# A change to a kernel

A Trainium2 kernel in raw Bass. Each change is traced through the code before it is run; then its result is given, and at the end why.

## The inputs

From the reference program:

~~~python
kernel_name = 'mk_flamingo_gated_d2_seqx_r2_78be30'
~~~

The reference program's inputs, by name, type and shape:

~~~text
x: float32 [8, 100, 512]
ctx_1024: float32 [8, 722, 512]
g_xattn: float32 [2]
g_ffn: float32 [2]
L0_xattn_wq_w: float32 [512, 512]
L0_xattn_wk_w: float32 [512, 512]
L0_xattn_wv_w: float32 [512, 512]
L0_xattn_dense_w: float32 [512, 512]
L0_xattn_wq_b: float32 [512]
L0_xattn_wk_b: float32 [512]
L0_xattn_wv_b: float32 [512]
L0_xattn_dense_b: float32 [512]
L0_ffn_w_gate: float32 [2048, 512]
L0_ffn_w_up: float32 [2048, 512]
L0_ffn_w_down: float32 [512, 2048]
L1_xattn_Wq: float32 [512, 512]
L1_xattn_bq: float32 [512]
L1_xattn_Wk: float32 [512, 512]
L1_xattn_bk: float32 [512]
L1_xattn_Wv: float32 [512, 512]
L1_xattn_bv: float32 [512]
L1_xattn_Wo: float32 [512, 512]
L1_xattn_bo: float32 [512]
L1_xattn_w1: float32 [64, 3]
L1_xattn_b1: float32 [64]
L1_xattn_w2: float32 [64, 64]
L1_xattn_b2: float32 [64]
L1_xattn_w3: float32 [1, 64]
L1_xattn_b3: float32 [1]
L1_ffn_gate_w: float32 [8, 512]
L1_ffn_w_gate: float32 [8, 2048, 512]
L1_ffn_w_up: float32 [8, 2048, 512]
L1_ffn_w_down: float32 [8, 512, 2048]
~~~

## The kernel

This version passes the check below. Parts that the changes do not touch are left out, as marked.

~~~python
from contextlib import ExitStack
import concourse.bass as bass
from concourse import mybir
F32 = mybir.dt.float32
F32R = mybir.dt.float32r
BF16 = mybir.dt.bfloat16
ALU = mybir.AluOpType
ACT = mybir.ActivationFunctionType
AX = mybir.AxisListType.X
P = 128
NB, NQ, D = 8, 100, 512
NK = 722
NH, DH = 16, 32
DC = D // P
# ... lines 15 to 21 left out
BANK = 512
INNER = 2048
NE = 8
CAP = NQ // NE * 2
SLOTS = NB * CAP
# ... lines 27 to 30 left out
FREE = 1
# ... lines 32 to 40 left out
class Mem:
# ... lines 42 to 48 left out
    def sb(self, name, shape, dt=F32):
        return self.ctx.enter_context(self.nc.sbuf_tensor(f"{self.tag}_{name}", shape, dt))
    def ps(self, name, shape, dt=F32):
        return self.ctx.enter_context(self.nc.psum_tensor(f"{self.tag}_{name}", shape, dt))
    def sem(self, name):
        self.sems.append(self.nc.alloc_semaphore(f"{self.tag}_{name}"))
        return self.sems[-1]
class Chain:
    def __init__(self, eng, sem):
        self.eng, self.sem, self.n, self.base = eng, sem, 0, 0
# ... lines 59 to 65 left out
        self.before, self.n, self.base = self.n, 0, 0
# ... lines 67 to 98 left out
def attention_stage(nc, S, layer, ctx_dram, wq, bq, wk, bk, wv, bv, wo, bo, mlp=None, following=()):
    L1 = mlp is not None
    tag = f"at{layer}"
    with ExitStack() as ctx:
        m = Mem(nc, ctx, tag)
        sb, ps, sem = m.sb, m.ps, m.sem
# ... lines 105 to 124 left out
        w_nat = [S.place(n) for n in range(3)]
        q_room = S.room[:, n_w:n_w + n_q]
        xnT = S.room[:, n_w + n_q:n_w + 3 * n_q].rearrange("p (c n) -> p c n", c=DC)
        at = 0 if L1 else n_w + n_q
# ... lines 129 to 151 left out
        tb = ps("tb", [P, 2, BANK])
        ob = ps("ob", [P, BANK])
        mb = ps("mb", [P, BANK])
        w_in = list(S.loads)
        wo_in = w_in[0] + 16
        S.loads[0] += 16
        whigh_ready, wT_ready, wT_copied, wT_mm = (sem(n) for n in ("whigh_ready", "wT_ready", "wT_copied", "wT_mm"))
        small_in, ctx_in, dve_own = (sem(n) for n in ("small_in", "ctx_in", "dve_own"))
        var_ready, std_ready, pre_done = (sem(n) for n in ("var_ready", "std_ready", "pre_done"))
        xn_ready, xnT_mm, xnT_ready, q_mm, q_out = (sem(n) for n in ("xn_ready", "xnT_mm", "xnT_ready", "q_mm", "q_out"))
        front_mm, high_done, front_out = (sem(n) for n in ("front_mm", "high_done", "front_out"))
        q_stored, q_in, pads_done, bias_added = (sem(n) for n in ("q_stored", "q_in", "pads_done", "bias_added"))
        qhigh_done, qm_ready = sem("qhigh_done"), sem("qm_ready")
        v_mm, v_act, v_dve = (sem(n) for n in ("v_mm", "v_act", "v_dve"))
        score_mm, max_ready, exp_done = (sem(n) for n in ("score_mm", "max_ready", "exp_done"))
        rd_ready, rdT_mm, rdT_ready, rdR_mm = (sem(n) for n in ("rd_ready", "rdT_mm", "rdT_ready", "rdR_mm"))
        pT_mm0, pT_mm1, pT_act, pT_dve = (sem(n) for n in ("pT_mm0", "pT_mm1", "pT_act", "pT_dve"))
        pv_mm, ot_ready, y_mm, x_done, group_own, rows_own = (sem(n) for n in ("pv_mm", "ot_ready", "y_mm", "x_done", "group_own", "rows_own"))
        if L1:
            first_exp, square_act, square_dve, score_out, stat_ready, h1_mm, h1_act, h2_mm, h2_act, t_mm, clip_ready, inv_ready, ratio_ready = (
                sem(n) for n in ("first_exp", "square_act", "square_dve", "score_out", "stat_ready", "h1_mm", "h1_act", "h2_mm", "h2_act", "t_mm", "clip_ready",
                                 "inv_ready", "ratio_ready"))
            w2_mm = sem("w2_mm")
# ... lines 175 to 193 left out
        with nc.Block() as block:
            @block.sync
            def _(sp):
# ... lines 197 to 212 left out
                sp.dma_start(w_nat[0], square(wo)).then_inc(S.room_in[0], 16)
# ... lines 214 to 218 left out
                def load_queries(b):
                    sp.dma_start(QT[:].rearrange("p c q -> p (c q)"), q_dram[bass.ds(b, 1)].rearrange("a p n -> p (a n)")).then_inc(q_in, 16)
# ... lines 221 to 232 left out
            def _(pe):
                pe.sem_inc(pT_mm1, FREE)
                pe.sem_inc(pv_mm, FREE)
                pe.sem_inc(xnT_mm, 2 * FREE)
                def transpose_weights(n):
                    pe.wait_ge(S.room_in[n % 3], w_in[n] if n < 3 else wo_in)
# ... lines 239 to 257 left out
                if L1:
                    pe.wait_ge(small_in, 16 * NSMALL)
                    nc.tensor.transpose(mb[0:DM, 0:DM], w2_nat[:], S.ident[0:DM, 0:DM]).then_inc(w2_mm, 1)
# ... lines 261 to 299 left out
                def batch(b, final):
# ... lines 301 to 349 left out
                    def transpose_rdenom():
                        pe.wait_ge(rd_ready, b + 1)
                        nc.tensor.transpose(mb[0:NH, 0:NQ], rdenom[0:NQ, :], S.ident[0:NQ, 0:NQ]).then_inc(rdT_mm, 1)
# ... lines 353 to 375 left out
                    else:
# ... lines 377 to 390 left out
                        nc.tensor.matmul(mb[0:P, 0:NH], w3_all[:], hid2[:], start=True, stop=True).then_inc(t_mm, 1)
# ... lines 392 to 405 left out
                    last.then_inc(y_mm, 1)
# ... lines 407 to 417 left out
            def _(act):
                act.sem_inc(pT_act, FREE)
                act.sem_inc(xnT_ready, FREE)
                if L1:
                    act.sem_inc(square_act, FREE)
                    act.sem_inc(square_dve, FREE)
                def weights_out(n, wT):
                    for i in range(DC):
                        act.wait_ge(wT_mm, DC * n + i + 1)
                        nc.scalar.copy(wT[:, i, :], wide[:, i, :]).then_inc(wT_copied if n in (0, 3) else whigh_ready, 1)
# ... lines 428 to 430 left out
                with act.Fori(0, NB // 2) as b2:
                    for r in range(2):
                        act.wait_ge(xnT_mm, 2 * FREE + b2 * 2 + r + 1)
                        nc.scalar.copy(xnT.rearrange("p c (b r q) -> p b r c q", r=2, q=NQ)[:, bass.ds(b2, 1), r],
                                       tb[:, r, 0:DC * NQ].rearrange("p (a c q) -> p a c q", a=1, c=DC)).then_inc(xnT_ready, 1)
# ... lines 436 to 438 left out
                def front(b, g, first=False):
                    act.wait_ge(front_mm, b * NF + g + 1)
                    bank = wide[:, g % 4, :]
                    if g == 0 and first:
                        act.wait_ge(pads_done, 1)
                    if g < KC:
                        nc.scalar.copy(ctxT[:, 0, :, g * P:g * P + sizes[g]],
                                       bank.rearrange("p (c k) -> p c k", c=DC)[:, :, 0:sizes[g]]).then_inc(high_done, 1)
# ... lines 447 to 450 left out
                def batch(b, final):
# ... lines 452 to 455 left out
                    def values_out(j):
                        act.wait_ge(v_mm, b * KC + j + 1)
                        nc.scalar.copy(V[0:sizes[j], j, :], tb[0:sizes[j], j % 2, :]).then_inc(v_act, 1)
# ... lines 459 to 478 left out
                    else:
# ... lines 480 to 501 left out
                        AHEAD = 3
# ... lines 503 to 516 left out
            def _(pool):
# ... lines 518 to 530 left out
                nc.gpsimd.affine_select(out=head_rows[:], in_=head_rows[:], compare_op=ALU.is_ge, fill=0.0, base=0,
                                        pattern=[[1, D]], channel_multiplier=-DH).then_inc(rows_own, 1)
                pool.wait_ge(rows_own, 2)
                nc.gpsimd.affine_select(out=head_rows[:], in_=head_rows[:], compare_op=ALU.is_ge, fill=0.0, base=DH - 1,
                                        pattern=[[-1, D]], channel_multiplier=DH).then_inc(rows_own, 1)
                pool.wait_ge(xn_ready, NB)
                pool.wait_ge(pre_done, 1)
                nc.gpsimd.tensor_tensor(S.X[0:NQ], S.X[0:NQ], bias_o[0:NQ, :].unsqueeze(1).broadcast_to([NQ, NB, D]), ALU.add).then_inc(bias_added, 1)
            @block.vector
            def _(dve):
                dve.sem_inc(pT_dve, FREE)
                dve.sem_inc(x_done, FREE)
# ... lines 543 to 549 left out
                nc.vector.tensor_scalar(std[0:NQ, :], mean_var[0:NQ, :, 1], LN_EPS, None, ALU.add).then_inc(var_ready, 1)
                dve.wait_ge(std_ready, 1)
                link(nc.vector.reciprocal(rstd[0:NQ, :], std[0:NQ, :]))
                with dve.Fori(0, NB // 2) as b2:
                    for r in range(2):
                        b = b2 * 2 + r
                        dve.wait_ge(xnT_mm, b2 * 2 + r + 1)
                        nc.vector.tensor_scalar(xn[0:NQ, r, :].unsqueeze(1), one(S.X[0:NQ], b), one(mean_var[0:NQ], b)[:, :, 0:1].rearrange("p a c -> p (a c)"),
                                                one(rstd[0:NQ], b), ALU.subtract, ALU.mult).then_inc(xn_ready, 1)
                def weights_out(n, w):
                    for i in range(DC):
                        dve.wait_ge(whigh_ready, DC * (n - 1) + i + 1)
                        nc.vector.tensor_tensor(w[:, 1, i, :], wide[:, i, :], w[:, 0, i, :].bitcast(F32), ALU.subtract).then_inc(wT_ready, 1)
# ... lines 563 to 565 left out
                for g in range(QG):
                    half, o = g // DC, g % DC
                    dve.wait_ge(q_mm, g + 1)
                    nc.vector.tensor_scalar(Q_half[half][:, :, o, :], wide[:, g % 4, 0:QB * NQ].rearrange("p (b q) -> p b q", b=QB),
                                            scale, bias_q[:, o:o + 1], ALU.mult, ALU.add).then_inc(q_out, 1)
# ... lines 571 to 583 left out
                def front(b, g):
                    dve.wait_ge(high_done, b * NF + g + 1)
                    bank = wide[:, g % 4, :]
                    if g < KC:
                        k = slice(g * P, g * P + sizes[g])
                        nc.vector.tensor_tensor(ctxT[:, 1, :, k], bank.rearrange("p (c k) -> p c k", c=DC)[:, :, 0:sizes[g]],
                                                ctxT[:, 0, :, k].bitcast(F32), ALU.subtract).then_inc(front_out, 1)
                    else:
                        o, half = (g - KC) // 2, (g - KC) % 2
                        k = slice(half * KHALF, (half + 1) * KHALF)
                        nc.vector.scalar_tensor_tensor(out=KT[:, 1, o, k], in0=bank[:, 0:KHALF], scalar=bias_k[:, o:o + 1],
                                                       in1=KT[:, 0, o, k].bitcast(F32), op0=ALU.add, op1=ALU.subtract).then_inc(front_out, 1)
                        r = g - KC - 1
                        if 0 <= r < HPC:
                            if r == 0:
                                dve.wait_ge(q_in, 16 * b + 16)
                            nc.vector.tensor_scalar(Qm[:, 0, :, r, :], QT[:], group[:, r:r + 1], None, ALU.mult).then_inc(qhigh_done, 1)
# ... lines 601 to 605 left out
                def batch(b, final):
# ... lines 607 to 610 left out
                    def values_out(j):
                        dve.wait_ge(v_mm, b * KC + j + 1)
                        nc.vector.tensor_copy(V[0:sizes[j], j, :], tb[0:sizes[j], j % 2, :]).then_inc(v_dve, 1)
# ... lines 614 to 646 left out
                    else:
# ... lines 648 to 651 left out
                        for h in range(NH + 1):
                            if h < NH:
                                dve.wait_ge(score_mm, b * NH + h + 1)
                                nc.vector.tensor_scalar(scores[0:NQ, h, :].rearrange("p (s k) -> p s k", s=2),
                                                        wide[0:NQ, 2 * (h % 2):2 * (h % 2) + 2, 0:KHALF], 0.0, -3.0e38,
                                                        ALU.add, ALU.max, accum_out=maxs[0:NQ, h:h + 1]).then_inc(score_out, 1)
                            if h >= 1:
                                dve.wait_ge(score_out, b * NH + h)
                                nc.vector.tensor_scalar(neg_max[0:NQ, h - 1:h], maxs[0:NQ, h - 1:h], -1.0, None, ALU.mult).then_inc(max_ready, 1)
# ... lines 661 to 675 left out
                        nc.vector.tensor_scalar(varr[0:NQ, :], sqsum[0:NQ, :], -1.0 / NK, 1.0 / (NK - 1), ALU.add, ALU.mult).then_inc(stat_ready, 1)
                        values_out(KC - 1)
                        next_front(-3)
                        dve.wait_ge(t_mm, b + 1)
# ... lines 680 to 684 left out
                        nc.vector.tensor_tensor(bias2[0:NQ, :], neg_max[0:NQ, :], ratio[0:NQ, :], ALU.mult).then_inc(ratio_ready, 1)
# ... lines 686 to 695 left out
                    nc.vector.tensor_tensor(OT[:], OT[:], bias_v[:].unsqueeze(2).broadcast_to([P, DC, NQ]), ALU.add).then_inc(ot_ready, 1)
# ... lines 697 to 701 left out
                    dve.wait_ge(y_mm, b + 1)
                    dve.wait_ge(bias_added, 1)
                    xb = one(S.X[0:NQ], b)
                    nc.vector.scalar_tensor_tensor(out=xb, in0=ob[0:NQ, :].unsqueeze(1), scalar=S.tanh_g[0:NQ, layer:layer + 1], in1=xb,
                                                   op0=ALU.mult, op1=ALU.add).then_inc(x_done, 1)
# ... lines 707 to 717 left out
                per = 3 + (3 + 3 + 2 if L1 else 0)
# ... lines 719 to 732 left out
def start_state(nc, ctx):
    S = State()
    m = Mem(nc, ctx, "all")
    S.X = m.sb("x", [P, NB, D])
    S.ident = m.sb("ident", [P, P])
    S.identb = m.sb("identb", [P, P], BF16)
    S.ones = m.sb("ones", [P, P])
    S.room = m.sb("room", [P, NH * NK])
    S.room_in = [m.sem(f"room_in{n}") for n in range(3)]
    S.loads = [0, 0, 0]
    S.tanh_g = m.sb("tanh_g", [P, 4])
    return S
def quantised_stage(nc, S, w_gate, w_up, w_down, following):
    with ExitStack() as ctx:
        m = Mem(nc, ctx, "ffn0")
        sb, ps, sem = m.sb, m.ps, m.sem
        RB = INNER // P
# ... lines 750 to 764 left out
        sg, hid, hz = sb("sg", [P, 2, BANK]), sb("hid", [P, INNER]), sb("hz", [P, INNER])
# ... lines 766 to 774 left out
        w_in = [[sem(f"w_in{n}_{k}") if n or k == 3 else None for k in range(4)] for n in range(3)]
        (abs_done, part_sum, sum_mm, tern_ready, wT_mm, wT_act, wT_dve, dve_own, var_ready, std_ready) = (sem(n) for n in (
            "abs_done", "part_sum", "sum_mm", "tern_ready", "wT_mm", "wT_act", "wT_dve", "dve_own", "var_ready", "std_ready"))
        (xq_ready, xqT_mm, xqT_ready, gu_mm, silu_done, h_part, hq_ready, hqT_mm, hqT_out, y_mm, x_done, step_ready) = (sem(n) for n in (
            "xq_ready", "xqT_mm", "xqT_ready", "gu_mm", "silu_done", "h_part", "hq_ready", "hqT_mm", "hqT_out", "y_mm",
            "x_done", "step_ready"))
        NT = RB * D // (2 * BANK)
# ... lines 782 to 786 left out
        with nc.Block() as block:
            @block.sync
            def _(sp):
                sp.dma_start(S.place(3), square(w_gate[3 * D:4 * D])).then_inc(w_in[0][3], 16)
                for k in range(4):
                    sp.dma_start(w_f[1][:, k * PIECE:(k + 1) * PIECE].rearrange("p (o i) -> p o i", i=D),
                                 square(w_up[k * D:(k + 1) * D])).then_inc(w_in[1][k], 16)
                for k in range(4):
                    sp.wait_ge(tern_ready, k + 1)
                    sp.dma_start(w_f[2][:, k * PIECE:(k + 1) * PIECE], w_down[k * P:(k + 1) * P]).then_inc(w_in[2][k], 16)
# ... lines 797 to 799 left out
            def _(pe):
# ... lines 801 to 804 left out
                for n in range(3):
# ... lines 806 to 808 left out
                    for k in range(NT):
                        count = NT * n + k
                        if n == 2 and k >= 2:
                            pe.wait_ge(wT_act if k % 2 == 0 else wT_dve, (2 * NT if k % 2 == 0 else 0) + k // 2)
                        elif count >= 2:
                            pe.wait_ge(wT_act, count - 1)
# ... lines 815 to 823 left out
                pe.wait_ge(wT_act, 2 * NT + NT // 2)
                pe.wait_ge(wT_dve, NT // 2)
# ... lines 826 to 839 left out
                def down(b):
# ... lines 841 to 852 left out
                    last.then_inc(y_mm, 1)
# ... lines 854 to 859 left out
            def _(act):
                act.sem_inc(hqT_out, FREE)
                def weights_out(n, k):
                    act.wait_ge(wT_mm, NT * n + k + 1)
                    nc.scalar.copy(matrix_part(n, k), tbank[k % 2][:]).then_inc(wT_act, 1)
                for n in range(3):
                    for k in range(4):
                        if n == 0 and k < 3:
                            act.wait_ge(S.room_in[k], gate_in[k])
                        else:
                            act.wait_ge(w_in[n][k], 16)
# ... lines 871 to 882 left out
                def hidden(b):
                    act.wait_ge(xqT_mm, b + 1)
                    nc.scalar.copy(xqT[:], tbank[0][:, 0:DC * P].rearrange("p (c k) -> p c k", c=DC)[:, :, 0:NQ]).then_inc(xqT_ready, 1)
                    act.wait_ge(step_ready, b + 1)
                    for n in range(NPC):
                        act.wait_ge(gu_mm, b * NPC + n + 1)
                        act.wait_ge(h_part, FREE + b * NPC + max(n - 1, 0))
                        nc.scalar.activation(sg[0:NQ, n % 2, :], gu[0:NQ, 2 * (n % 2), :], ACT.Silu, scale=gu_step[0:NQ, 0:1]).then_inc(silu_done, 1)
                def down(b):
                    for half in range(2):
                        act.wait_ge(hqT_mm, 2 * b + half + 1)
                        if half == 0:
                            act.wait_ge(y_mm, FREE + b)
                        nc.scalar.copy(hqT[:, 8 * half:8 * half + 8, :], tbank[half][:, 0:8 * NQ].rearrange("p (k q) -> p k q", k=8)).then_inc(hqT_out, 1)
# ... lines 897 to 902 left out
            def _(dve):
                dve.sem_inc(x_done, FREE)
                dve.sem_inc(y_mm, FREE)
                dve.sem_inc(h_part, FREE)
                link = Chain(dve, dve_own)
                def weights_out(n, k):
                    dve.wait_ge(wT_mm, NT * n + k + 1)
                    nc.vector.tensor_copy(matrix_part(n, k), tbank[k % 2][:]).then_inc(wT_dve, 1)
# ... lines 911 to 916 left out
                nc.vector.tensor_scalar(std[0:NQ, :], mean_var[0:NQ, :, 1], LN_EPS, None, ALU.add).then_inc(var_ready, 1)
# ... lines 918 to 921 left out
                def quantise_rows(b):
# ... lines 923 to 928 left out
                    nc.vector.tensor_scalar(xq[0:NQ, :], xn[0:NQ, :], -ROUND, None, ALU.add).then_inc(xq_ready, 1)
                    nc.vector.tensor_scalar(gu_step[0:NQ, :], w_step[0:NQ, 0:2], x_step[0:NQ, :], None, ALU.mult).then_inc(step_ready, 1)
                def hidden_part(b, n):
                    dve.wait_ge(step_ready, b + 1)
                    dve.wait_ge(silu_done, b * NPC + n + 1)
                    nc.vector.scalar_tensor_tensor(out=hid[0:NQ, n * BANK:(n + 1) * BANK], in0=gu[0:NQ, 2 * (n % 2) + 1, :],
                                                   scalar=gu_step[0:NQ, 1:2], in1=sg[0:NQ, n % 2, :], op0=ALU.mult, op1=ALU.mult).then_inc(h_part, 1)
                def batch(b, left):
# ... lines 937 to 944 left out
                    nc.vector.tensor_scalar(hq[0:NQ, :], hz[0:NQ, :], -ROUND, None, ALU.add).then_inc(hq_ready, 1)
# ... lines 946 to 952 left out
                    dve.wait_ge(y_mm, FREE + b + 1)
                    xb = one(S.X[0:NQ], b)
                    nc.vector.scalar_tensor_tensor(out=xb, in0=ob[0:NQ, :].unsqueeze(1), scalar=y_step[0:NQ, :], in1=xb,
                                                   op0=ALU.mult, op1=ALU.add).then_inc(x_done, 1)
                for n in range(3):
                    dve.wait_ge(abs_done, 4 * (n + 1))
                    nc.vector.tensor_reduce(abs_sum[:, n:n + 1], abs_part[:, n, :], axis=AX, op=ALU.add).then_inc(part_sum, 1)
# ... lines 960 to 962 left out
                    for k in range(4):
# ... lines 964 to 966 left out
                        if n >= 2 and k == 0:
                            dve.wait_ge(wT_mm, NT * (n - 1))
                        nc.vector.tensor_scalar(tern[:, n % 2, k * PIECE:(k + 1) * PIECE], r, -ROUND, None, ALU.add).then_inc(tern_ready, 1)
# ... lines 970 to 981 left out
                per = 6 + 6
# ... lines 983 to 988 left out
def mixture_stages(nc, S, gate_w, w_gate, w_up, w_down, out):
    with ExitStack() as ctx:
        m = Mem(nc, ctx, "moe")
        xinT = m.sb("xinT", [P, DC, NE, NB, CAP])
        scatter = m.sb("scatter", [2 * HALF, NB, 2, NQ])
        W = ExpertWeights(m, S, w_gate, w_up, w_down)
        routing_stage(nc, S, gate_w, xinT, scatter, W)
        yT = m.sb("yT", [P, DC, NB, NE, CAP])
# ... lines 997 to 999 left out
IB = INNER // P
LOAD = 4
NL = 3 * IB // LOAD
NSLOT = 6
class ExpertWeights:
    def __init__(self, m, S, w_gate, w_up, w_down):
        self.w_gate, self.w_up, self.w_down = w_gate, w_up, w_down
        size = LOAD * D
        self.places = [S.room[:, n * size:(n + 1) * size] for n in range(NSLOT - 1)] + [m.sb("w_last", [P, size])[:]]
        self.w_in = [m.sem(f"w_in{i}") for i in range(NSLOT)]
    def down_source(self, row):
        return self.w_down.rearrange("e (o p) i -> p (e o) i", p=P)[:, bass.ds(row, 1), :]
    def load(self, sp, e, n, row=None):
        if n < 2 * IB // LOAD:
            w, k = (self.w_gate, self.w_up)[n % 2], LOAD
            src = w[bass.ds(e, 1)].rearrange("a (o p) i -> p (a o) i", p=P)[:, (n // 2) * LOAD:(n // 2 + 1) * LOAD, :]
        else:
            src, k = self.down_source(e * DC + n - 2 * IB // LOAD if row is None else row), 1
        sp.dma_start(self.places[n % NSLOT].rearrange("p (o i) -> p o i", o=k), src).then_inc(self.w_in[n % NSLOT], 16)
def routing_stage(nc, S, gate_w, xinT, scatter, W):
    PAIRS = NB * NE
    with ExitStack() as ctx:
        m = Mem(nc, ctx, "route")
        sb, ps, sem = m.sb, m.ps, m.sem
        gw, gwT = sb("gw", [NE, D]), sb("gwT", [P, DC, NE])
        stats, mean_var = sb("stats", [P, NB, 6]), sb("mean_var", [P, NB, 2])
        std, rstd = sb("std", [P, NB]), sb("rstd", [P, NB])
        xs = sb("xs", [P, 2, D])
        xT = sb("xT", [P, 2, DC, NQ])
        logits = sb("logits", [P, NB, NE])
# ... lines 1030 to 1037 left out
        onehot = sb("onehot", [P, NB, NE * CAP])
        gated = sb("gated", [P, NB, NE * CAP])
        hot_b, gated_b = sb("hot_b", [P, 2, NE * CAP]), sb("gated_b", [P, 2, NE * CAP])
        tb = ps("tb", [P, 2, BANK])
        lb, rb, gb0 = (ps(n, [P, BANK]) for n in ("lb", "rb", "gb"))
        gb = [gb0, rb]
        xb_ps = [ps("xb_ps", [P, 2, BANK]), tb]
        (gw_in, gwT_mm, gwT_ready, xs_ready, xT_mm, xT_ready, logit_mm, logit_out, sub_done, exp_done, aff_ready, affT_mm,
         mask_ready, mask_mm, mask_out, rank_mm, hot_ready, batch_ready, gather_mm, gather_dve, gather_act, gatedT_mm, gatedT_out, dve_own,
         pool_own, var_ready, std_ready) = (sem(n) for n in (
# ... lines 1048 to 1050 left out
        with nc.Block() as block:
            @block.sync
            def _(sp):
                sp.dma_start(gw[:], gate_w).then_inc(gw_in, 16)
                for n in range(NSLOT):
                    W.load(sp, 0, n)
# ... lines 1057 to 1065 left out
            def _(pe):
                pe.sem_inc(gatedT_mm, 2 * FREE)
                pe.wait_ge(gw_in, 16)
                for c in range(DC):
                    last = nc.tensor.transpose(rb[:, c * NE:(c + 1) * NE], gw[:, c * P:(c + 1) * P], S.ident[0:NE, 0:NE])
                last.then_inc(gwT_mm, 1)
                pe.wait_ge(gwT_ready, 1)
                with pe.Fori(0, NB // 2) as b2:
                    for r in range(2):
                        pe.wait_ge(xs_ready, b2 * 2 + r + 1)
                        for c in range(DC):
                            last = nc.tensor.transpose(tb[:, r, c * NQ:(c + 1) * NQ], xs[0:NQ, r, c * P:(c + 1) * P], S.ident[0:NQ, 0:NQ])
                        last.then_inc(xT_mm, 1)
                    pe.wait_ge(logit_out, FREE + b2)
                    for r in range(2):
                        pe.wait_ge(xT_ready, b2 * 2 + r + 1)
                        for c in range(DC):
                            last = nc.tensor.matmul(lb[0:NQ, r * NE:(r + 1) * NE], xT[:, r, c, :], gwT[:, c, :], start=(c == 0), stop=(c == DC - 1))
                    last.then_inc(logit_mm, 1)
                pe.wait_ge(aff_ready, 1)
                nc.tensor.transpose(rb[0:PAIRS, 0:NQ], aff[0:NQ, :], S.ident[0:NQ, 0:NQ]).then_inc(affT_mm, 1)
                pe.wait_ge(mask_ready, 1)
                nc.tensor.transpose(lb[0:NQ, 0:PAIRS], maskT[:], S.ident[0:PAIRS, 0:PAIRS]).then_inc(mask_mm, 1)
# ... lines 1089 to 1091 left out
                with pe.Fori(0, NB // 2) as b2:
                    for r in range(2):
# ... lines 1094 to 1097 left out
                        for c in range(DC):
                            last = nc.tensor.matmul(xb_ps[r][:, c // 2, (c % 2) * NE * CAP:(c % 2 + 1) * NE * CAP], xs[0:NQ, r, c * P:(c + 1) * P],
# ... lines 1100 to 1102 left out
                        for h in range(2):
                            last = nc.tensor.transpose(gb[r][0:2 * HALF, h * NQ:(h + 1) * NQ],
                                                       gated_b[0:NQ, r, h * 2 * HALF:(h + 1) * 2 * HALF], S.ident[0:NQ, 0:NQ])
                        last.then_inc(gatedT_mm, 1)
            def gather_half(copy, b, r, half):
                for c in (2 * half, 2 * half + 1):
                    last = copy(xinT[:, c, :, bass.ds(b, 1), :],
                                xb_ps[r][:, half, (c % 2) * NE * CAP:(c % 2 + 1) * NE * CAP].rearrange("p (e a s) -> p e a s", e=NE, a=1))
                return last
            @block.scalar
            def _(act):
                act.sem_inc(gatedT_out, 2 * FREE)
                act.sem_inc(gather_act, 2 * FREE)
                act.wait_ge(var_ready, 1)
                nc.scalar.activation(std[0:NQ, :], std[0:NQ, :], ACT.Sqrt).then_inc(std_ready, 1)
                with act.Fori(0, NB // 2) as b2:
                    for r in range(2):
                        act.wait_ge(xT_mm, b2 * 2 + r + 1)
                        nc.scalar.copy(xT[:, r], tb[:, r, 0:DC * NQ].rearrange("p (c q) -> p c q", c=DC)).then_inc(xT_ready, 1)
                act.wait_ge(sub_done, 1)
                nc.scalar.activation(logits[0:NQ], logits[0:NQ], ACT.Exp).then_inc(exp_done, 1)
                with act.Fori(0, NB // 2) as b2:
                    for r in range(2):
                        b = b2 * 2 + r
                        act.wait_ge(gather_mm, b + 1)
                        gather_half(nc.scalar.copy, b, r, 1).then_inc(gather_act, 1)
                        act.wait_ge(gatedT_mm, 2 * FREE + b + 1)
                        nc.scalar.copy(one(scatter[:], b), gb[r][0:2 * HALF, 0:2 * NQ].rearrange("p (a h q) -> p a h q", a=1, h=2)).then_inc(gatedT_out, 1)
            @block.vector
            def _(dve):
                dve.sem_inc(logit_out, FREE)
                dve.sem_inc(gather_dve, 2 * FREE)
                link = Chain(dve, dve_own)
                dve.wait_ge(gwT_mm, 1)
                nc.vector.tensor_copy(gwT[:], rb[:, 0:DC * NE].rearrange("p (c e) -> p c e", c=DC)).then_inc(gwT_ready, 1)
# ... lines 1138 to 1142 left out
                link(last)
                nc.vector.tensor_scalar(std[0:NQ, :], mean_var[0:NQ, :, 1], LN_EPS, None, ALU.add).then_inc(var_ready, 1)
                dve.wait_ge(std_ready, 1)
                link(nc.vector.reciprocal(rstd[0:NQ, :], std[0:NQ, :]))
                def normalise(b, r):
                    return nc.vector.tensor_scalar(xs[0:NQ, r, :].unsqueeze(1), one(S.X[0:NQ], b),
                                                   one(mean_var[0:NQ], b)[:, :, 0:1].rearrange("p a c -> p (a c)"),
                                                   one(rstd[0:NQ], b), ALU.subtract, ALU.mult)
                with dve.Fori(0, NB // 2) as b2:
                    for r in range(2):
                        normalise(b2 * 2 + r, r).then_inc(xs_ready, 1)
                    dve.wait_ge(logit_mm, b2 + 1)
                    nc.vector.tensor_copy(logits[0:NQ, bass.ds(b2 * 2, 2), :], lb[0:NQ, 0:2 * NE].rearrange("p (r e) -> p r e", r=2)).then_inc(logit_out, 1)
                dve.wait_ge(logit_out, FREE + NB // 2)
                link(nc.vector.tensor_reduce(top[0:NQ, :], logits[0:NQ], axis=AX, op=ALU.max))
                nc.vector.tensor_tensor(logits[0:NQ], logits[0:NQ], top[0:NQ, :].unsqueeze(2).broadcast_to([NQ, NB, NE]),
                                        ALU.subtract).then_inc(sub_done, 1)
                dve.wait_ge(exp_done, 1)
                link(nc.vector.tensor_reduce(total[0:NQ, :], logits[0:NQ], axis=AX, op=ALU.add))
                link(nc.vector.reciprocal(total[0:NQ, :], total[0:NQ, :]))
                nc.vector.tensor_tensor(aff[0:NQ, :].rearrange("p (b e) -> p b e", b=NB), logits[0:NQ],
                                        total[0:NQ, :].unsqueeze(2).broadcast_to([NQ, NB, NE]), ALU.mult).then_inc(aff_ready, 1)
                dve.wait_ge(affT_mm, 1)
                nc.vector.tensor_copy(affT[:], rb[0:PAIRS, 0:NQ])
                link(nc.vector.tensor_copy(work[:], rb[0:PAIRS, 0:NQ]))
                for k in range(CAP // 8):
                    link(nc.vector.max(best[:, k, :], work[:]))
                    link(nc.vector.match_replace(work[:], best[:, k, :], work[:], -1.0))
                nc.vector.tensor_scalar(maskT[:], work[:], 0.0, None, ALU.is_lt).then_inc(mask_ready, 1)
                dve.wait_ge(mask_mm, 1)
                nc.vector.tensor_copy(mask[0:NQ, :], lb[0:NQ, 0:PAIRS]).then_inc(mask_out, 1)
                dve.wait_ge(rank_mm, 1)
                dve.wait_ge(mask_out, 1)
                link(nc.vector.tensor_tensor(rank[0:NQ, :], rb[0:NQ, 0:PAIRS], mask[0:NQ, :], ALU.mult))
                hot = onehot[0:NQ].rearrange("p b (e s) -> p (b e) s", e=NE)
                link(nc.vector.tensor_tensor(hot, rank[0:NQ, :].unsqueeze(2).broadcast_to([NQ, PAIRS, CAP]),
                                             slot[0:NQ, :].unsqueeze(1).broadcast_to([NQ, PAIRS, CAP]), ALU.is_equal))
                link(nc.vector.tensor_tensor(gated[0:NQ].rearrange("p b (e s) -> p (b e) s", e=NE), hot,
                                             aff[0:NQ, :].unsqueeze(2).broadcast_to([NQ, PAIRS, CAP]), ALU.mult))
                with dve.Fori(0, NB // 2) as b2:
                    for r in range(2):
                        b = b2 * 2 + r
                        dve.wait_ge(gatedT_mm, b + 1)
                        normalise(b, r)
                        nc.vector.tensor_copy(hot_b[0:NQ, r, :].unsqueeze(1), one(onehot[0:NQ], b))
                        nc.vector.tensor_copy(gated_b[0:NQ, r, :].unsqueeze(1), one(gated[0:NQ], b)).then_inc(batch_ready, 1)
                    for r in range(2):
                        b = b2 * 2 + r
# ... lines 1191 to 1215 stand in the diff
            @block.sync
            def _(sp):
                with sp.Fori(0, NE - 1) as e:
                    down_rows = [sp.snap(e * DC + d) for d in range(DC)]
                    for n in range(NSLOT, NL + NSLOT):
                        sp.wait_ge(t_mm, e * NGRP + last_group(n - NSLOT) + 1)
                        if 2 * IB // LOAD <= n < NL:
                            W.load(sp, e, n, down_rows[n - 2 * IB // LOAD])
                        elif n < NL:
                            W.load(sp, e, n)
                        else:
                            W.load(sp, e + 1, n - NL)
                for n in range(NSLOT, NL):
                    sp.wait_ge(t_mm, (NE - 1) * NGRP + last_group(n - NSLOT) + 1)
# ... lines 1230 to 1320 stand in the diff
        sb, ps, sem = m.sb, m.ps, m.sem
        K = 2 * HALF
        y_b = sb("y_b", [P, 2, DC, 2 * K])
        scat_b = sb("scat_b", [K, 2, 2, NQ])
        y_nat = sb("y_nat", [K, 2, 2, D])
        res = sb("res", [P, 2, D])
        tb = ps("tb", [P, 2, 2, BANK])
        ob = ps("ob", [P, 2, BANK])
        batch_ready, yT_mm, y_act, y_dve, o_mm, res_ready = (sem(n) for n in ("batch_ready", "yT_mm", "y_act", "y_dve", "o_mm", "res_ready"))
        out_done = [sem("out_done0"), sem("out_done1")]
        with nc.Block() as block:
            @block.vector
            def _(dve):
                dve.sem_inc(res_ready, 2 * FREE)
                with dve.Fori(0, NB // 2) as b2:
                    for r in range(2):
                        b = b2 * 2 + r
                        nc.vector.tensor_copy(y_b[:, r].rearrange("p c (a n) -> p c a n", a=1),
                                              yT[:, :, bass.ds(b, 1)].rearrange("p c a e s -> p c a (e s)"))
                        nc.vector.tensor_copy(scat_b[:, r].unsqueeze(1), one(scatter[:], b)).then_inc(batch_ready, 1)
                    for r in range(2):
                        dve.wait_ge(yT_mm, b2 * 4 + 2 * r + 2)
                        nc.vector.tensor_copy(y_nat[:, r, 1, :], tb[0:K, r, 1, :]).then_inc(y_dve, 1)
                    for r in range(2):
                        b = b2 * 2 + r
                        dve.wait_ge(o_mm, b + 1)
                        dve.wait_ge(out_done[r], 16 * FREE + b2 * 16)
                        nc.vector.scalar_tensor_tensor(out=res[0:NQ, r, :].unsqueeze(1), in0=ob[0:NQ, r, :].unsqueeze(1), scalar=S.tanh_g[0:NQ, 3:4],
                                                       in1=one(S.X[0:NQ], b), op0=ALU.mult, op1=ALU.add).then_inc(res_ready, 1)
            @block.scalar
            def _(act):
                act.sem_inc(out_done[0], 16 * FREE)
                act.sem_inc(out_done[1], 16 * FREE)
                with act.Fori(0, NB // 2) as b2:
                    for r in range(2):
                        act.wait_ge(yT_mm, b2 * 4 + 2 * r + 1)
                        nc.scalar.copy(y_nat[:, r, 0, :], tb[0:K, r, 0, :]).then_inc(y_act, 1)
                    for r in range(2):
                        act.wait_ge(res_ready, 2 * FREE + b2 * 2 + r + 1)
                        act.dma_start(out[bass.ds(b2 * 2 + r, 1)].rearrange("a q d -> q (a d)"), res[0:NQ, r, :]).then_inc(out_done[r], 16)
                act.wait_ge(out_done[0], 16 * FREE + 16 * (NB // 2))
                act.wait_ge(out_done[1], 16 * FREE + 16 * (NB // 2))
            @block.tensor
            def _(pe):
                with pe.Fori(0, NB // 2) as b2:
                    for r in range(2):
                        b = b2 * 2 + r
                        pe.wait_ge(batch_ready, b + 1)
                        for h in range(2):
                            for c in range(DC):
                                last = nc.tensor.transpose(tb[0:K, r, h, c * P:(c + 1) * P], y_b[:, r, c, h * K:(h + 1) * K], S.ident[:])
# ... lines 1372 to 1379 left out
def flamingo(nc, x, ctx_1024, g_xattn, g_ffn, a0, f0, a1, mlp, f1, out):
    with ExitStack() as ctx:
        S = start_state(nc, ctx)
        weights = lambda a: [square(w) for w in (a[0], a[2], a[4])]
        setup_stage(nc, S, x, g_xattn, g_ffn, weights(a0))
        attention_stage(nc, S, 0, ctx_1024, *a0, following=[square(f0[0][n * D:(n + 1) * D]) for n in range(3)])
# ... lines 1386 to 1393 left out
def kernel(**inputs):
# ... lines 1395 to 1404 left out
    out = nc.dram_tensor("out_0_dram", (NB, NQ, D), F32, kind="ExternalOutput").ap()
# ... lines 1406 to 1408 left out
~~~

## The check

Each version is built for the chip and then run in the instruction-level simulator with its race detector on. The run must end, and the outputs must be finite and agree with the reference within bounds. A version can fail by a data race, a semaphore race, a deadlock, NaN or inf, wrong values, a read of memory that it has not written, or a refusal by the build. The simulator fills memory that was never written with NaN and refuses most reads of bytes that still belong to an earlier tile. The race detector takes semaphore waits and drains, with what follows from them, as order. Queue order serves between TensorE's matmuls and transposes, except in the row-tile case below; on another engine it does not order a compute instruction's write after an earlier compute instruction's read, whatever the distance. It also counts as data races, when nothing orders them, two engines on one PSUM bank and 32-partition quadrant, reads included; two matmuls from different row tiles of one tiling mode into one bank and quadrant; and two Pool instructions in which different Q7 cores both read or both write the same 16 partitions, the cores being counted from each operand's start partition. A wait on an engine's compute instruction covers its earlier compute instructions. Most reads of SBUF or PSUM bytes last written under another tensor's name are refused, padding included.

## Change 1, to the kernel above

~~~diff
--- before.py
+++ after.py
@@ -1191,25 +1191,29 @@
                         dve.wait_ge(gather_mm, b + 1)
                         gather_half(nc.vector.tensor_copy, b, r, 0).then_inc(gather_dve, 1)
 def experts_stage(nc, S, W, xinT, yT):
-    NU = IB + IB // 2
-    NGRP = 2 * NU
+    NGU = 2 * IB
+    NGRP = NGU + DC * IB // 4
+    AHEAD = 2
+    NT, NHB, NW = 3, 3, 4
     with ExitStack() as ctx:
         m = Mem(nc, ctx, "exp")
         sb, ps, sem = m.sb, m.ps, m.sem
         w_nat = W.places
-        wT = sb("wT", [P, 4, BANK])
-        xe = sb("xe", [P, DC, SLOTS])
-        sg = sb("sg", [P, 2, SLOTS])
-        hT = sb("hT", [P, IB, SLOTS])
-        tb = ps("tb", [P, 4, BANK])
-        hb = ps("hb", [P, 2, BANK])
+        wT = sb("wT", [P, 2, NW, BANK], F32R)
+        xe = sb("xe", [P, DC, 2, SLOTS], F32R)
+        hT = sb("hT", [P, IB, 2, SLOTS], F32R)
+        gate_sum, up_sum, sg, hid = (sb(n, [P, 2, SLOTS]) for n in ("gate_sum", "up_sum", "sg", "hid"))
+        part, y_rest = sb("part", [P, NHB, SLOTS]), sb("y_rest", [P, SLOTS])
+        tb = ps("tb", [P, NT, BANK])
+        hb = ps("hb", [P, NHB, BANK])
         yb = ps("yb", [P, 2, BANK])
-        (xe_ready, t_mm, wT_act, wT_dve, h_mm, silu_done, h_ready, y_mm, y_out) = (sem(n) for n in (
-            "xe_ready", "t_mm", "wT_act", "wT_dve", "h_mm", "silu_done", "h_ready", "y_mm", "y_out"))
+        (xe_high, xe_ready, t_mm, w_high, w_rest, p_mm, part_out, sum_out, silu_done, hid_ready, h_high, h_ready, y_mm, y_part, y_out) = (
+            sem(n) for n in ("xe_high", "xe_ready", "t_mm", "w_high", "w_rest", "p_mm", "part_out", "sum_out", "silu_done", "hid_ready",
+                             "h_high", "h_ready", "y_mm", "y_part", "y_out"))
         def group_load(g):
-            if g < 2 * IB:
+            if g < NGU:
                 return 2 * (g // 2 // LOAD) + g % 2
-            return 2 * IB // LOAD + (g - 2 * IB) // 4
+            return 2 * IB // LOAD + (g - NGU) // 4
         def last_group(n):
             return max(g for g in range(NGRP) if group_load(g) == n)
         with nc.Block() as block:
@@ -1230,91 +1234,137 @@
                     W.load(sp, NE - 1, n)
             @block.tensor
             def _(pe):
-                pe.sem_inc(h_mm, FREE)
-                with pe.Fori(0, NE) as e:
-                    def transposes(u):
-                        for g in (2 * u, 2 * u + 1):
-                            n = group_load(g)
-                            pe.wait_ge(W.w_in[n % NSLOT], e * (16 * (NL // NSLOT)) + 16 * (n // NSLOT + 1))
-                            done, per = (wT_act if g % 2 == 0 else wT_dve), NGRP // 2
-                            pe.wait_ge(done, FREE + e * per + ((g - 4) // 2 + 1 if g >= 4 else 0))
-                            for t in range(4):
-                                if g < 2 * IB:
-                                    at = (u % LOAD) * D + t * P
-                                else:
-                                    at = ((g - 2 * IB) % 4) * 4 * P + t * P
-                                last = nc.tensor.transpose(tb[:, g % 4, t * P:(t + 1) * P], w_nat[n % NSLOT][:, at:at + P], S.ident[:])
-                            last.then_inc(t_mm, 1)
-                    def products(u):
-                        pe.wait_ge(wT_act, FREE + e * (NGRP // 2) + u + 1)
-                        if u < IB:
-                            if u == 0:
-                                pe.wait_ge(xe_ready, e + 1)
-                            pe.wait_ge(h_ready, FREE + e * IB + max(u - 1, 0))
-                            for k in range(2):
-                                if k == 1:
-                                    pe.wait_ge(wT_dve, FREE + e * (NGRP // 2) + u + 1)
-                                for c in range(DC):
-                                    last = nc.tensor.matmul(hb[:, u % 2, k * SLOTS:(k + 1) * SLOTS], wT[:, (2 * u + k) % 4, c * P:(c + 1) * P],
-                                                            xe[:, c, :], start=(c == 0), stop=(c == DC - 1))
-                            last.then_inc(h_mm, 1)
-                        else:
-                            d, part = (u - IB) // 2, (u - IB) % 2
-                            if part == 0:
-                                pe.wait_ge(h_ready, FREE + e * IB + IB)
-                                pe.wait_ge(y_out, FREE + e * DC + max(d - 1, 0))
-                            for k in range(2):
-                                if k == 1:
-                                    pe.wait_ge(wT_dve, FREE + e * (NGRP // 2) + u + 1)
-                                for t in range(4):
-                                    i = 8 * part + 4 * k + t
-                                    last = nc.tensor.matmul(yb[:, d % 2, 0:SLOTS], wT[:, (2 * u + k) % 4, t * P:(t + 1) * P], hT[:, i, :],
-                                                            start=(i == 0), stop=(i == IB - 1))
-                            if part == 1:
-                                last.then_inc(y_mm, 1)
-                    transposes(0)
-                    for u in range(NU):
-                        if u + 1 < NU:
-                            transposes(u + 1)
-                        products(u)
-            def weights_out(eng, copy, e, g, done):
-                eng.wait_ge(t_mm, e * NGRP + g + 1)
-                copy(wT[:, g % 4, :], tb[:, g % 4, :]).then_inc(done, 1)
+                pe.sem_inc(w_rest, FREE)
+                def transposes(e, g, first=False):
+                    n = group_load(g) if g < NGRP else NL + group_load(g - NGRP)
+                    pe.wait_ge(W.w_in[n % NSLOT], e * (16 * (NL // NSLOT)) + 16 * (n // NSLOT + 1))
+                    if not first:
+                        pe.wait_ge(w_rest, FREE + e * NGRP + g - NT + 1)
+                    k = g % NGRP
+                    at = (k // 2 % LOAD) * D if k < NGU else ((k - NGU) % 4) * 4 * P
+                    for t in range(4):
+                        last = nc.tensor.transpose(tb[:, g % NT, t * P:(t + 1) * P], w_nat[n % NSLOT][:, at + t * P:at + (t + 1) * P], S.ident[:])
+                    last.then_inc(t_mm, 1)
+                def product(e, g, bank, operand, start, stop):
+                    def one_of(part, t, start, stop):
+                        n = 2 * SLOTS if part == 0 else SLOTS
+                        x = operand(t)
+                        return nc.tensor.matmul(bank[:, 0:n], wT[:, part, g % NW, t * P:(t + 1) * P],
+                                                x.rearrange("p a s -> p (a s)") if part == 0 else x[:, 0, :], start=start, stop=stop)
+                    pe.wait_ge(w_high, e * NGRP + g + 1)
+                    for t in range(3):
+                        one_of(0, t, start and t == 0, False)
+                    pe.wait_ge(w_rest, FREE + e * NGRP + g + 1)
+                    for t in range(4):
+                        one_of(1, t, False, False)
+                    return one_of(0, 3, False, stop)
+                def products(e, g):
+                    if g < NGU:
+                        if g == 0:
+                            pe.wait_ge(xe_ready, e + 1)
+                        pe.wait_ge(sum_out, FREE + e * NGU + max(g - NHB + 1, 0))
+                        product(e, g, hb[:, g % NHB], lambda c: xe[:, c], True, True).then_inc(p_mm, 1)
+                    else:
+                        d, k = (g - NGU) // 4, (g - NGU) % 4
+                        pe.wait_ge(h_ready, e * IB + 4 * k + 4)
+                        if k == 0:
+                            pe.wait_ge(y_out, FREE + e * DC + max(d - 1, 0))
+                        last = product(e, g, yb[:, d % 2], lambda t: hT[:, 4 * k + t], k == 0, k == 3)
+                        if k == 3:
+                            last.then_inc(y_mm, 1)
+                def expert(e, final):
+                    for g in range(NGRP):
+                        if not (final and g + AHEAD >= NGRP):
+                            transposes(e, g + AHEAD)
+                        products(e, g)
+                for g in range(AHEAD):
+                    transposes(0, g, first=True)
+                with pe.Fori(0, NE - 1) as e:
+                    expert(e, False)
+                expert(NE - 1, True)
             @block.scalar
             def _(act):
-                act.sem_inc(wT_act, FREE)
-                with act.Fori(0, NE) as e:
-                    for u in range(NU + 1):
-                        if u < NU:
-                            weights_out(act, nc.scalar.copy, e, 2 * u, wT_act)
-                        if 1 <= u <= IB:
-                            k = u - 1
-                            act.wait_ge(h_mm, FREE + e * IB + k + 1)
-                            act.wait_ge(h_ready, FREE + e * IB + max(k - 1, 0))
-                            nc.scalar.activation(sg[:, k % 2, :], hb[:, k % 2, 0:SLOTS], ACT.Silu).then_inc(silu_done, 1)
+                def high_bits(e, g):
+                    act.wait_ge(t_mm, e * NGRP + g + 1)
+                    nc.scalar.copy(wT[:, 0, g % NW, :], tb[:, g % NT, :]).then_inc(w_high, 1)
+                def tokens(e):
+                    nc.scalar.copy(xe[:, :, 0, :].rearrange("p c (a n) -> p c a n", a=1),
+                                   xinT[:, :, bass.ds(e, 1)].rearrange("p c a b s -> p c a (b s)")).then_inc(xe_high, 1)
+                def expert(e, final):
+                    for g in range(NGRP + 1):
+                        if g < NGRP and not (final and g + AHEAD >= NGRP):
+                            high_bits(e, g + AHEAD)
+                        if 1 <= g <= NGU:
+                            act.wait_ge(p_mm, e * NGU + g)
+                            nc.scalar.copy(part[:, (g - 1) % NHB, :], hb[:, (g - 1) % NHB, SLOTS:2 * SLOTS]).then_inc(part_out, 1)
+                        if g > NGU and (g - NGU) % 4 == 0:
+                            d = (g - NGU) // 4 - 1
+                            act.wait_ge(y_mm, e * DC + d + 1)
+                            act.wait_ge(y_out, FREE + e * DC + d)
+                            nc.scalar.copy(y_rest[:], yb[:, d % 2, SLOTS:2 * SLOTS]).then_inc(y_part, 1)
+                        if 3 <= g <= NGU + 1 and g % 2 == 1:
+                            u = (g - 3) // 2
+                            act.wait_ge(sum_out, FREE + e * NGU + 2 * u + 1)
+                            nc.scalar.activation(sg[:, u % 2, :], gate_sum[:, u % 2, :], ACT.Silu).then_inc(silu_done, 1)
+                        if 6 <= g <= NGU + 2 and g % 2 == 0 or g == NGU + 3:
+                            u = (g - 6) // 2 if g % 2 == 0 else IB - 1
+                            act.wait_ge(hid_ready, e * IB + u + 1)
+                            nc.scalar.copy(hT[:, u, 0, :], hid[:, u % 2, :]).then_inc(h_high, 1)
+                        if g == NGU + 2 and not final:
+                            act.wait_ge(p_mm, e * NGU + NGU)
+                            tokens(e + 1)
+                tokens(0)
+                for g in range(AHEAD):
+                    high_bits(0, g)
+                with act.Fori(0, NE - 1) as e:
+                    expert(e, False)
+                expert(NE - 1, True)
             @block.vector
             def _(dve):
-                dve.sem_inc(wT_dve, FREE)
-                dve.sem_inc(h_ready, FREE)
+                dve.sem_inc(sum_out, FREE)
                 dve.sem_inc(y_out, FREE)
-                def take_tokens(e):
-                    nc.vector.tensor_copy(xe[:].rearrange("p c (a n) -> p c a n", a=1),
-                                          xinT[:, :, bass.ds(e, 1)].rearrange("p c a b s -> p c a (b s)")).then_inc(xe_ready, 1)
-                with dve.Fori(0, NE) as e:
-                    dve.wait_ge(h_mm, FREE + e * IB)
-                    take_tokens(e)
-                    for u in range(NU + 1):
-                        if u < NU:
-                            weights_out(dve, nc.vector.tensor_copy, e, 2 * u + 1, wT_dve)
-                        if 1 <= u <= IB:
-                            k = u - 1
-                            dve.wait_ge(silu_done, e * IB + k + 1)
-                            nc.vector.tensor_tensor(hT[:, k, :], hb[:, k % 2, SLOTS:2 * SLOTS], sg[:, k % 2, :], ALU.mult).then_inc(h_ready, 1)
-                        if u > IB and (u - IB) % 2 == 0:
-                            d = (u - IB) // 2 - 1
-                            dve.wait_ge(y_mm, e * DC + d + 1)
-                            nc.vector.tensor_copy(yT[:, d, :, bass.ds(e, 1), :],
-                                                  yb[:, d % 2, 0:SLOTS].rearrange("p (b a s) -> p b a s", b=NB, a=1)).then_inc(y_out, 1)
+                def rest(e, g):
+                    dve.wait_ge(w_high, e * NGRP + g + 1)
+                    nc.vector.tensor_tensor(wT[:, 1, g % NW, :], tb[:, g % NT, :], wT[:, 0, g % NW, :].bitcast(F32), ALU.subtract).then_inc(w_rest, 1)
+                def tokens(e):
+                    dve.wait_ge(xe_high, e + 1)
+                    nc.vector.tensor_tensor(xe[:, :, 1, :].rearrange("p c (a n) -> p c a n", a=1),
+                                            xinT[:, :, bass.ds(e, 1)].rearrange("p c a b s -> p c a (b s)"),
+                                            xe[:, :, 0, :].rearrange("p c (a n) -> p c a n", a=1).bitcast(F32), ALU.subtract).then_inc(xe_ready, 1)
+                def hidden_rest(e, u):
+                    dve.wait_ge(h_high, e * IB + u + 1)
+                    nc.vector.tensor_tensor(hT[:, u, 1, :], hid[:, u % 2, :], hT[:, u, 0, :].bitcast(F32), ALU.subtract).then_inc(h_ready, 1)
+                def expert(e, final):
+                    for g in range(NGRP + 2):
+                        if g < NGRP and not (final and g + AHEAD >= NGRP):
+                            rest(e, g + AHEAD)
+                        if 7 <= g <= NGU + 3 and g % 2 == 1:
+                            hidden_rest(e, (g - 7) // 2)
+                        if g == NGU + 3:
+                            hidden_rest(e, IB - 1)
+                        if 2 <= g <= NGU + 1:
+                            k, u = g - 2, (g - 2) // 2
+                            dve.wait_ge(part_out, e * NGU + k + 1)
+                            nc.vector.tensor_tensor((gate_sum, up_sum)[k % 2][:, u % 2, :], hb[:, k % NHB, 0:SLOTS], part[:, k % NHB, :],
+                                                    ALU.add).then_inc(sum_out, 1)
+                        if 4 <= g <= NGU + 2 and g % 2 == 0:
+                            u = (g - 4) // 2
+                            dve.wait_ge(sum_out, FREE + e * NGU + 2 * u + 2)
+                            dve.wait_ge(silu_done, e * IB + u + 1)
+                            nc.vector.tensor_tensor(hid[:, u % 2, :], up_sum[:, u % 2, :], sg[:, u % 2, :], ALU.mult).then_inc(hid_ready, 1)
+                        if g > NGU + 1 and (g - NGU) % 4 == 1:
+                            d = (g - NGU) // 4 - 1
+                            dve.wait_ge(y_part, e * DC + d + 1)
+                            nc.vector.tensor_tensor(yT[:, d, :, bass.ds(e, 1), :], yb[:, d % 2, 0:SLOTS].rearrange("p (b a s) -> p b a s", b=NB, a=1),
+                                                    y_rest[:].rearrange("p (b a s) -> p b a s", b=NB, a=1), ALU.add).then_inc(y_out, 1)
+                        if g == NGU + 2 and not final:
+                            tokens(e + 1)
+                tokens(0)
+                for g in range(AHEAD):
+                    rest(0, g)
+                with dve.Fori(0, NE - 1) as e:
+                    expert(e, False)
+                expert(NE - 1, True)
 def combine_stage(nc, S, scatter, yT, out):
     with ExitStack() as ctx:
         m = Mem(nc, ctx, "comb")
~~~

### Trace

1. The diff, hunk by hunk.
   - Constants: `NGU`=32, `NGRP`=32+4·16/4=48 (previously 2·24=48), `AHEAD`=2, `NT, NHB, NW`=3, 3, 4.
   - Buffers: `wT`, `xe` and `hT` become F32R with a high/rest axis. `gate_sum`, `up_sum`, `hid`, `part` and `y_rest` are new. PSUM is `tb` 3, `hb` 3, `yb` 2 banks.
   - Semaphores: fifteen, among them `w_high`, `w_rest`, `p_mm`, `part_out`, `sum_out`, `h_high` and `y_part`.
   - `group_load`: `NGU` replaces `2 * IB`, same value.
   - PE: transposes run two groups ahead, also into the next expert. Each product has three terms.
   - ACT: high parts, `part`, `y_rest`, Silu, high tokens.
   - DVE: rests, sums, `hid`, `yT`, rest tokens. The last expert is peeled on all three engines.

2. Space. CAP=24 and SLOTS=192. New: 16384+6144+24576+4·1536+2304+768=56320 bytes, against 25088 before. Printed live tensors: X 16384, ident/identb/ones 1280, room 46208, tanh 16, xinT 24576, scatter 6400, w_last 8192, yT 24576, in all 127632. The sum is 183952, well below the limit of about 208 KiB. PSUM is exactly 8 banks, and no printed outer tensor holds one.

3. Weight loads against the untouched sync block. Groups 0..31 use loads 0..7 and groups 32..47 loads 8..11. For g=48, n=12+0 and the wait is e*32+16*3, which equals expert e+1's first-load count. Sync issues that load at n=12 after `last_group(6)`=30, long before PE trip 46 needs it. Load 1 follows group 31. Down loads use slots 2..5 with count 32. The DMA into a slot follows `t_mm` of that slot's last transposing group, so no overwrite. The final expert skips g+2>=48 on PE, ACT and DVE alike.

4. `tb` and `wT` reuse. 48 divides by both 3 and 4, so the slots continue across experts. `transposes(e, g)` waits FREE+48e+g-2, meaning rest g-3 is done, the bank's former user; for g=2 it waits 1. ACT reads the bank first and DVE waits `w_high`, so those reads do not collide. ACT overwrites `wT` slot of g+2 after its `t_mm`; that transpose was queued behind product g-2, and the PSUM page of the Trainium skill says matmuls complete in program order. DVE's old read of the high part was waited on by that product through `w_rest`.

5. Does `pe.sem_inc(w_rest, FREE)` mix with DVE's increments? Only PE waits on it, and PE increments first. DVE's first increment follows `w_high`, then `t_mm`, then a PE transpose queued after the increment. Every wait therefore counts a fixed set. `sum_out` and `y_out` are seeded by their producer, DVE.

6. `hb` reuse, where 32 is not a multiple of 3. Trip 0 of the next expert waits FREE+32(e+1)+0, all former sums, as do g=1 and g=2. g=3 waits for one sum, the user of bank 0. g=31 waits for 29, covering k=28, bank 1. ACT's read precedes DVE's through `part_out`, so `sum_out` covers both. `part[j%3]` is rewritten only after `p_mm` of j, which followed sum j-3.

7. Product arithmetic. Part 0 streams 384 columns (hi·hi and hi·rest), and part 1 adds rest·hi to the first 192. The start flag is on t=0 only, over all 384 columns. The last matmul is again part 0, t=3, over 384, carrying stop. For down, start falls at k=0, t=0 and stop at k=3; interleaved transposes go to other banks. ACT copies 192:384 and DVE adds the halves. Block indices: `at`=(u%4)·512, or k·512 for down with `hT[:, 4k+t]`, agreeing with the load layouts. F32R operands are written by F32R-output instructions, and each DVE add has one PSUM input. Only the rest·rest term is dropped.

8. `gate_sum[u%2]`, written at DVE trip 2u+2, was read by Silu u-2. DVE's `hid` u-2 at trip 2u waited `silu_done` for it. `sg[u%2]`, written by ACT at trip 2u+3: ACT's trip 2u+2 waited `hid_ready` of u-2. For u=15 the Silu is at trip 33, and hid 13 was awaited at 32.

9. Same-engine write-after-read on DVE. `up_sum[u%2]` is rewritten at trip 2u+3 and was read by hid u-2. Is queue order the only link? No: `hidden_rest(u-2)` stands first in that trip and waits `h_high`, which ACT raised after `hid_ready`. Next, `hid[u%2]` is rewritten at trip 2u+4 and read by `hidden_rest(u-2)` at 2u+3. `dve.wait_ge(sum_out, FREE + e * NGU + 2 * u + 2)` awaits sum 2u+1, issued after that read in trip 2u+3; it covers it. For u=15: read at 33, sum 31 at 33, wait at 34. Across experts, hidden_rest 14 and 15 run at trip 35 and the next expert's sums are awaited before its first `hid`.

10. `hT` rewriting in expert e+1 follows `hid_ready`, hence products of e+1, queued after all down products of e. `h_ready` has no seed, and its waits e*16+4k+4 have none either; 16 increments per expert (trips 7..35 odd give 0..14, trip 35 adds 15).

11. Tokens. ACT at trip 34 waits `p_mm` for 32 products, then writes `xe` high; DVE waits `xe_high` e+2 and writes the rest. PE's reads of both halves and DVE's own earlier read precede that `p_mm`. The rearranged views have three free dimensions, 4×1×192.

12. `y`. ACT acts at 36, 40, 44, 48 and DVE at 37, 41, 45, 49, inside the ranges 49 and 50. `y_rest` is overwritten after FREE+4e+d outputs, so d-1 was read. `yb[d%2]` is rewritten after d-1 outputs, so d-2 is out; d=0 and d=1 wait for all of the former expert.

13. Deadlock. DVE trip L needs ACT trips up to L. ACT trip L needs PE transposes of trip L, products up to L-1 and DVE up to L-1. PE products L need DVE up to L-1, with one exception: L=35 needs `h_ready` 16 from DVE trip 35. DVE 35 needs rest 37, whose transpose PE issues before product 35; `h_high` 16 comes from ACT 35, needing hid 15 of DVE 34, needing Silu 15 of ACT 33. No cycle. Trip 47 transposes group 49 after rest 46, issued in DVE trip 44.

14. Weighing. No fault appears in slots, counts, flags or operands. The riskiest access is DVE's rewrite of `hid[u%2]` after its own read, closed by the `sum_out` wait for 2u+2. What remains is rounding size in the split products and unseen builder checks. The forecast is a pass.

Verdict before the run: it passes the check (chance of passing: 88 in 100).

### Result

The version passed the check.

## Why change 1 passed

A near version deadlocked:

~~~text
DeadlockException: Deadlock detected!
simulate(): machine quiescent with 7 timeline(s) still parked — deadlock:
  Core 0: PE waits for DVE, DVE waits for ACT, ACT waits for PE.
  The program has branches, so an instruction said to be still to come may never run.
  Core 0: PE is stuck at I-7536 (EventSemaphore, just before kernel.py:1252): exp_h_ready (Sem120) is 15 and must be >= 16. DVE I-9380 (TensorTensor, kernel.py:1336) adds 1 on each pass of its loop, and DVE is stuck in that loop at I-9716; 31 more instructions would add to it.
[cut]
~~~

From that version to this one:

~~~diff
--- before.py
+++ after.py
@@ -1307,6 +1307,6 @@
                             act.wait_ge(sum_out, FREE + e * NGU + 2 * u + 1)
                             nc.scalar.activation(sg[:, u % 2, :], gate_sum[:, u % 2, :], ACT.Silu).then_inc(silu_done, 1)
-                        if 6 <= g <= NGU + 4 and g % 2 == 0:
-                            u = (g - 6) // 2
+                        if 6 <= g <= NGU + 2 and g % 2 == 0 or g == NGU + 3:
+                            u = (g - 6) // 2 if g % 2 == 0 else IB - 1
                             act.wait_ge(hid_ready, e * IB + u + 1)
                             nc.scalar.copy(hT[:, u, 0, :], hid[:, u % 2, :]).then_inc(h_high, 1)
@@ -1339,6 +1339,8 @@
                         if g < NGRP and not (final and g + AHEAD >= NGRP):
                             rest(e, g + AHEAD)
-                        if 7 <= g <= NGU + 5 and g % 2 == 1:
+                        if 7 <= g <= NGU + 3 and g % 2 == 1:
                             hidden_rest(e, (g - 7) // 2)
+                        if g == NGU + 3:
+                            hidden_rest(e, IB - 1)
                         if 2 <= g <= NGU + 1:
                             k, u = g - 2, (g - 2) // 2
~~~

The tight place is the last down product of the first output block, PE trip 35. `pe.wait_ge(h_ready, e * IB + 4 * k + 4)` asks for e*16+16, so hidden block 15 must be complete before PE goes on. The code keeps this possible with `or g == NGU + 3` on ACT and `if g == NGU + 3:` with `hidden_rest(e, IB - 1)` on DVE. At trip 35 ACT needs only transpose 37, which PE issues before product 35, and `hid` 15 from DVE trip 34. DVE then raises `h_ready` to 16.

In the near version ACT copied block 15 at `NGU + 4` = 36 and DVE subtracted at 37. ACT trip 36 begins with `high_bits` of group 38, whose transpose PE queues only after product 35. Its `y_mm` wait, also ahead of the copy, needs product 35 too. The message shows this cycle: `exp_h_ready (Sem120) is 15 and must be >= 16`, with PE waiting for DVE, DVE for ACT and ACT for PE. That ACT stood at the `t_mm` wait is likely; the print does not name its instruction.

The deciding rule comes from the code: each engine passes its waits in program order, so a wait must not need work queued behind itself. No run on a chip is shown.

The trace in hindsight. The forecast was right. Step 13 decided it: it singled out "L=35 needs `h_ready` 16 from DVE trip 35" and followed the chain through ACT 35, DVE 34 and ACT 33. Step 9 has one false phrase: "`hidden_rest(u-2)` stands first in that trip". `rest(e, g + AHEAD)` stands first; `hidden_rest` comes second, still ahead of the sum, so the closure holds. Step 14 named the `hid` rewrite as the riskiest access, while the near version broke at the trip 35 handover. The pass settles the doubts left there about split-product rounding and builder checks. No step rested on left-out lines.

To carry over. When a software pipeline across engines carries a tail into the next phase, take the first consumer that needs the last item and check that every wait ahead of its producers can be met by work the consumer's engine queued earlier.
